# A change to a kernel

A Trainium2 kernel in raw Bass. Each change is traced through the code before it is run; then its result is given, and at the end why.

## The inputs

The reference program's inputs, by name, type and shape:

~~~text
x: float32 [4, 256, 128]
ctx_512: float32 [4, 512, 64]
g_xattn: float32 [2]
g_ffn: float32 [2]
L0_xattn_Wk: float32 [128, 128]
L0_xattn_bk: float32 [128]
L0_xattn_Wq: float32 [128, 128]
L0_xattn_bq: float32 [128]
L0_xattn_Wv: float32 [128, 128]
L0_xattn_bv: float32 [128]
L0_xattn_Wck: float32 [64, 128]
L0_xattn_bck: float32 [128]
L0_xattn_Wcq: float32 [128, 128]
L0_xattn_bcq: float32 [128]
L0_xattn_Wcv: float32 [64, 128]
L0_xattn_bcv: float32 [128]
L0_xattn_Wp: float32 [128, 128]
L0_xattn_bp: float32 [128]
L0_ffn_ln_gamma: float32 [128]
L0_ffn_ln_beta: float32 [128]
L0_ffn_fc1_q: int32 [128, 512]
L0_ffn_fc1_scales: float32 [1, 512]
L0_ffn_fc1_bias: float32 [512]
L0_ffn_fc2_q: int32 [512, 128]
L0_ffn_fc2_scales: float32 [4, 128]
L0_ffn_fc2_bias: float32 [128]
L1_xattn_Wq: float32 [128, 1024]
L1_xattn_Wk: float32 [64, 1024]
L1_xattn_Wv: float32 [64, 1024]
L1_xattn_Wo: float32 [1024, 128]
L1_xattn_bo: float32 [128]
L1_ffn_gate_w: float32 [16, 128]
L1_ffn_w1: float32 [16, 128, 512]
L1_ffn_w2: float32 [16, 512, 128]
~~~

## The kernel

This version passes the check below. Parts that the changes do not touch are left out, as marked.

~~~python
from contextlib import ExitStack
import concourse.bass as bass
from concourse import mybir
F32 = mybir.dt.float32
F32R = mybir.dt.float32r
BF16 = mybir.dt.bfloat16
I32 = mybir.dt.int32
U32 = mybir.dt.uint32
ALU = mybir.AluOpType
ACT = mybir.ActivationFunctionType
X = mybir.AxisListType.X
P = 128
B, T, C = 4, 256, 128
TC, CC = 512, 64
QT, KT = T // P, TC // P
H, D0, D1 = 16, 8, 64
G = 4
NG = H // G
FF = 512
FT = FF // P
E = 16
TILES = B * QT
CAP = int(1.25 * B * T / E)
CAP += CAP % 2
SLOTS = E * CAP
ST = SLOTS // P
EPS = 1e-5
NEG = -1e30
FAR = 1e6
# ... lines 30 to 37 left out
class Chain:
    def __init__(self, eng, sem):
        self.eng, self.sem, self.n = eng, sem, 0
    def __call__(self, ins):
        self.n += 1
        ins.then_inc(self.sem, 1)
        self.eng.wait_ge(self.sem, self.n)
def build(nc, x, ctx, ctxT, w0, columns, rows, fc_q, heads_w, w1, w2, out):
    place = [(nc.sbuf_base + 31) // 32 * 32]
    def sb(name, shape, dt=F32, at=None):
        size = 2 if dt == BF16 else 4
        for n in shape[1:]:
            size *= n
        offset = place[0] if at is None else at
        if at is None:
            place[0] += (size + 31) // 32 * 32
        return nc.alloc_sbuf_tensor_at(name, shape, dt, offset=offset)
    with ExitStack() as stack:
# ... lines 56 to 62 left out
        fc1b, gwT = cols[:, 9:9 + FT], cols[:, 9 + FT:9 + FT + E]
# ... lines 64 to 69 left out
        tg = sb("tg", [P, 4])
        ident = sb("ident", [P, P])
        identb = sb("identb", [P, P], BF16)
        causal = sb("causal", [P, P], BF16)
        tri = sb("tri", [P, P], BF16)
        pick_sum = sb("pick_sum", [P, 2, P])
        onesb = sb("onesb", [P, P], BF16)
        ones32 = sb("ones32", [P, 32])
        nd = sb("nd", [P, 2 * G])
        mhalf = sb("mhalf", [P, TILES])
        iota_i = sb("iota_i", [P, E], I32)
        iota_e = sb("iota_e", [P, E])
        x_all = sb("x_all", [P, TILES, C])
        KC_at = place[0]
        KC = sb("KC", [P, H, TC], F32R)
        KS_at = place[0]
        KS = sb("KS", [P, H, T], F32R)
        QS_at = place[0]
# ... lines 88 to 90 left out
        QH_at = place[0]
        QH = sb("QH", [P, H, T], F32R)
        QL = sb("QL", [ROWS, H, T], F32R)
        w2_all = sb("w2_all", [P, E, FT, C], at=QS_at)
        Pc_at = place[0]
# ... lines 96 to 98 left out
        w1_all = sb("w1_all", [P, E, FF], at=KC_at)
# ... lines 100 to 118 left out
        y = sb("y", [P, QT, C])
        xn1 = sb("xn1", [P, QT, C])
        tmp = sb("tmp", [P, QT, C])
        hi = sb("hi", [P, 3 * T], F32R)
        lo = sb("lo", [P, 3 * T], F32R)
        x1 = sb("x1", [P, QT, C])
# ... lines 125 to 131 left out
        R = sb("R", [P, 2, 2, T], at=OT_at)
# ... lines 133 to 135 left out
        Pz2_at = place[0]
        Pz2 = sb("Pz2", [P, 2, T])
        oT = sb("oT", [P, T], at=Pz2_at)
        stats = sb("stats", [P, TILES, 6])
# ... lines 140 to 167 stand in the diff
        drop = late("drop", [P, TILES])
        slot = late("slot", [P, TILES])
        slot_i = late("slot_i", [P, TILES], U32)
        assert place[0] <= nc.sbuf_usable_end, (place[0], nc.sbuf_usable_end)
        zrow = x1[:, 0, :]
        PS = stack.enter_context(nc.psum_tensor("PS", [P, 8, 512], F32))
        MX, STB, AV, MISC = 0, 2, 6, 7
        x_slots = nc.dram_tensor("x_slots", (SLOTS, C), F32)
# ... lines 176 to 178 left out
        y_slots = nc.dram_tensor("y_slots", (SLOTS, C), F32)
# ... lines 180 to 185 left out
        s_w1 = sem("s_w1")
# ... lines 187 to 215 left out
        TS = {n: sem(n) for n in t_names}
        s_back = [sem(f"s_back{t}") for t in range(TILES)]
        block = stack.enter_context(nc.Block())
        def end_of_batch(eng, key):
            eng.drain().then_inc(arrived, 1)
            if key == "pe":
                for _ in range(KEEP_WARM):
                    eng.matmul(PS[:, 4, 0:P], ident[:, :], ident[:, :], start=True, stop=True)
            eng.wait_ge(released[key], 1)
            eng.sem_clear(released[key])
        def r_rows(sp, g):
            sp.wait_ge(S["sum_sb"], g + 1)
            if g >= 2:
                sp.wait_ge(S[f"rinv_in{g % 2}"], 32 * (g // 2))
            sp.dma_start(r_dram[g % 2], rsum[0:P:32, :]).then_inc(S["rinv_out"], 16)
            sp.wait_ge(S["rinv_out"], 16 * (g + 1))
            if g >= 2:
                sp.wait_ge(S["un_ok"], g - 1)
            for i in range(2):
                sp.dma_start(R[D1 * i:D1 * i + D1, g % 2, :, :], r_dram[g % 2, i:G:2, :].partition_broadcast(D1)
                             ).then_inc(S[f"rinv_in{g % 2}"], 16)
        AB_BANKS = (0, 1, 4, 7, 0, 1)
        SPLIT = ((4, 0, 0, TC, 3), (2, 0, 0, T, 0), (2, T, T, T, 1), (3, 0, 2 * T, T, 2))
        PAIR_BANKS = (2, 3, 6)
# ... lines 240 to 245 stand in the diff
        @block.sync
        def _(sp):
            for half in range(2):
                sp.dma_start(cT[half * CC:half * CC + CC, :], ctxT[0]).then_inc(S["cT_in"], 16)
            sp.dma_start(x_all[:, :, :], x.rearrange("b (t p) c -> p (b t) c", p=P)).then_inc(s_x, 16)
            sp.dma_start(w0_sb[:, :, :], w0).then_inc(s_w0, 16)
            sp.dma_start(cols[:, :], columns).then_inc(s_cols, 16)
            sp.dma_start(bcast[:, :], rows[0:2 * C + 4].partition_broadcast(P)).then_inc(s_rows, 16)
            sp.dma_start(heads_sb[:, :, :], heads_w).then_inc(s_heads, 16)
            sp.dma_start(fcq[:, :, :], fc_q).then_inc(s_fcq, 16)
            sp.dma_start(fcs[:, :, :].rearrange("p a f -> p (a f)"),
                         rows[2 * C + 4:2 * C + 4 + 2 * FF].partition_broadcast(P)).then_inc(s_fcq, 16)
            sp.wait_ge(s_zrow, 1)
            sp.dma_start(x_slots[:, :].rearrange("(t p) c -> p t c", p=P),
                         zrow.unsqueeze(1).broadcast_to([P, ST, C])).then_inc(s_zslots, 16)
            def load_ctxT(b, s):
                for half in range(2):
                    sp.dma_start(cT[half * CC:half * CC + CC, :], ctxT[bass.ds(b, 1)].rearrange("o c k -> (o c) k")
                                 ).then_inc(S[s], 16)
            def load_ctx(b):
                sp.dma_start(ctx_sb[:, :, :],
                             ctx[bass.ds(b, 1)].rearrange("o (t p) c -> p (o t) c", p=P)).then_inc(S["ctx_in"], 16)
            def stack(dst, src, off, w, parts, s):
                for j, part in enumerate(parts):
                    sp.dma_start(dst[D0 * j:D0 * j + D0, :, :].bitcast(F32),
                                 src[part, :, off:off + w].rearrange("(h d) k -> d h k", d=D0)).then_inc(S[s], 16)
# ... lines 272 to 309 left out
            with sp.Fori(0, B - 1) as b:
# ... lines 311 to 315 left out
                r_rows(sp, 0)
                parts_x()
                stack_x()
                r_rows(sp, 1)
                r_rows(sp, 2)
# ... lines 321 to 331 stand in the diff
                sp.wait_ge(TS["t_ysb"], q + 1)
                sp.dma_start(y_slots[q * 4 * CAP:(q + 1) * 4 * CAP, :].rearrange("(e s) c -> s e c", s=CAP),
                             YB[:, 4 * q:4 * q + 4, :]).then_inc(TS["t_yw"], 16)
            for t in range(TILES):
                sp.wait_ge(TS["t_out"], t + 1)
                sp.dma_start(out[t // QT, (t % QT) * P:(t % QT + 1) * P, :], xm[:, t, :]).then_inc(TS["t_d"], 16)
            sp.wait_ge(TS["t_d"], 16 * TILES)
        @block.gpsimd
        def _(pool):
            link = Chain(pool, s_pool0)
            def diagonal(t, op, fill, base=0, step=-1, mult=1):
                return pool.affine_select(out=t[:, :], in_=t[:, :], compare_op=op, fill=fill, base=base,
                                          pattern=[[step, P]], channel_multiplier=mult)
            pool.memset(mhalf[:, :], -0.5)
            pool.memset(pick_sum[:, :, :], 0.0)
            link(pool.memset(ident[:, :], 0.0))
            diagonal(ident, ALU.not_equal, 1.0).then_inc(s_ones, 1)
# ... lines 349 to 351 left out
            link(pool.memset(tri[:, :], 1.0))
# ... lines 353 to 365 left out
            def rsqrt_next():
                pool.wait_ge(S["p_var"], 1)
                pool.tensor_tensor(rstd[:, QT:2 * QT], ve[:, QT:2 * QT], mhalf[:, 0:QT], ALU.pow).then_inc(S["p_rstd"], 1)
# ... lines 369 to 383 left out
            def rsqrt(n):
                pool.wait_ge(S["var"], n)
                pool.tensor_tensor(rstd[:, 0:QT], ve[:, 0:QT], mhalf[:, 0:QT], ALU.pow).then_inc(S["rstd_ok"], 1)
            def causal_weights():
                for g in range(NG):
                    pool.wait_ge(S["self_ok"], 2 * g + 2)
                    for a in (0, 2):
                        v = Ps[:, :, a * P:(a + 1) * P]
                        pool.affine_select(out=v, in_=v, compare_op=ALU.is_ge, fill=0.0, base=0,
# ... lines 393 to 395 left out
            def divide(g):
# ... lines 397 to 399 left out
                pool.tensor_tensor(u, u, R[:, g % 2, :, :], ALU.mult).then_inc(S["un_ok"], 1)
            def sum_tiles(g, c):
# ... lines 402 to 405 left out
                    pool.wait_ge(S["pz_ok"], n)
                pool.wait_ge(S["e1_ok"], n + 1)
                pool.tensor_tensor(Pz2[:, :, :].rearrange("p a b -> p (a b)"), Pc[:, c, 0:2 * T], Pc[:, c, 2 * T:4 * T], ALU.add
# ... lines 409 to 417 stand in the diff
                        elif (g, c) in DIVIDE_AFTER:
                            divide(DIVIDE_AFTER.index((g, c)))
            causal_weights()
# ... lines 421 to 423 left out
            with pool.Fori(0, B - 1) as b:
                causal_weights()
                attention1(True)
                clear(early)
                pool.wait_ge(S["o1_sb"], 1)
# ... lines 429 to 442 stand in the diff
                pool.indirect_dma_start(Yg[:, t, :], None, y_slots[:, :],
                                        bass.IndirectOffsetOnAxis(slot_i[:, t:t + 1], 0),
                                        bounds_check=SLOTS - 1, oob_is_err=False).then_inc(s_back[t], 16)
        @block.scalar
        def _(act):
            act.wait_ge(s_rows, 16)
            act.activation(tg[:, :], gates, ACT.Tanh).then_inc(s_tanh, 1)
            act.wait_ge(s_cols, 16)
            def high(n):
                bank, at, off, w, bias = SPLIT[n]
# ... lines 453 to 455 left out
                act.activation(hi[:, off:off + w], PS[:, bank, at:at + w], ACT.Identity, bias=b0_sb[:, bias:bias + 1]
                               ).then_inc(S["split_hi"], 1)
            def neg_max0(g, turned, n, done):
                act.wait_ge(S[turned], n)
                for q in (QS, QC):
                    act.activation(q[ONE0:END0, G * g:G * g + G, :],
                                   PS[0:2 * G, MISC, 0:T].unsqueeze(1).broadcast_to([2 * G, G, T]), ACT.Copy, scale=-1.0
# ... lines 463 to 479 left out
            def attention0():
                for g in range(NG):
                    for u in range(6):
                        n = 6 * g + u
                        act.wait_ge(S["st_ps"], n + 1)
                        bank = STB + 2 * (n % 2)
# ... lines 486 to 489 left out
                        else:
                            c = u - 1 if u < 3 else u - 2
                            act.activation(Pc[:, c, :], PS[:, bank:bank + 2, :].rearrange("p a b -> p (a b)"),
                                           ACT.Exp, scale=SCALE0).then_inc(S["exp_ok"], 1)
                    if g + 1 < NG:
                        neg_max0(g + 1, "mt_ps", g + 1, "mt_sb")
            def mlp(bank):
                for f in range(FT):
                    act.wait_ge(S["f_ps"], 2 * (f // 2) + 2)
                    h = PS[:, bank + f // 2, (f % 2) * T:(f % 2 + 1) * T]
# ... lines 500 to 506 left out
            def attention1(beside):
                for g in range(NG):
                    for c in range(G):
                        n = G * g + c
                        act.wait_ge(S["s1_ps"], n + 1)
# ... lines 512 to 517 stand in the diff
                        neg_max1(g + 1, "t1_ps", g + 1, "t1_sb")
                    if beside and g == 0:
                        high(0)
                    elif beside and g == 1:
# ... lines 522 to 539 left out
            end_of_batch(act, "act")
            with act.Fori(0, B - 1) as b:
                attention0()
                attention1(True)
# ... lines 544 to 551 stand in the diff
            for e in range(E):
                act.wait_ge(TS["t_h"], e + 1)
                if e >= 2:
                    act.wait_ge(TS["t_y"], e - 1)
                act.activation(hT[:, e % 2, :, :].rearrange("p f s -> p (f s)"), PS[:, e % 2, 0:FT * CAP],
                               ACT.Gelu_apprx_tanh).then_inc(TS["t_g"], 1)
        @block.tensor
        def _(pe):
            def mm(o, l, r, start=True, stop=True):
                return pe.matmul(o, l, r, start=start, stop=stop)
            pe.wait_ge(s_ones, 1)
            pe.wait_ge(s_w0, 16)
            def products_of_weights():
                pe.wait_ge(s_heads, 16)
                for n in range(NG + 2):
                    if n >= 4:
                        pe.wait_ge(s_ab_sb, n - 3)
                    bank = AB_BANKS[n]
                    if n < NG:
                        for c in range(G):
                            h = G * n + c
                            last = mm(PS[:, bank, c * P:(c + 1) * P].rearrange("p (a b) -> p a b", a=2), wqT_sb[:, h, :],
# ... lines 574 to 580 left out
            def project_ctx():
# ... lines 582 to 586 left out
                mm(PS[:, 4, :], w0_sb[:, 4, :], cT[:, :]).then_inc(S["ctx_ps"], 1)
# ... lines 588 to 590 left out
            def project_x():
                pe.wait_ge(S["p_xT_sb"], 1)
                for j in range(3):
                    mm(PS[:, 2 + j // 2, (j % 2) * T:(j % 2 + 1) * T], w0_sb[:, j, :], xnT_next[:, :]).then_inc(S["proj_ps"], 1)
# ... lines 595 to 609 left out
            def max_self(g, c, name="mx", n0=0):
                n, h = 3 * c, G * g + c
                bank = mx_slot(n0 + n, name + "_ok", 0)
# ... lines 613 to 617 left out
            def max_cross(g, c, t, name="mx", n0=0):
                n, h = 3 * c + 1 + t, G * g + c
                bank = mx_slot(n0 + n, name + "_ok", 0)
                mm(PS[:, bank, :], QC[0:ROWS, h, t * P:(t + 1) * P], KC[0:ROWS, h, :]).then_inc(S[name + "_ps"], 1)
# ... lines 622 to 641 left out
            pe.wait_ge(s_ab_sb, NG + 2)
# ... lines 643 to 646 left out
            def st_slot(n):
                if n >= 2:
                    full, part = divmod(n - 1, 6)
                    pe.wait_ge(S["self_ok"], 2 * full + (0, 1, 1, 1, 2, 2)[part])
                    if 4 * full + (0, 0, 1, 2, 2, 3)[part]:
                        pe.wait_ge(S["exp_ok"], 4 * full + (0, 0, 1, 2, 2, 3)[part])
                return STB + 2 * (n % 2)
            def st_self(g, j):
# ... lines 655 to 657 left out
                bank = st_slot(n)
# ... lines 659 to 663 left out
            def st_cross(g, c):
# ... lines 665 to 667 left out
                bank = st_slot(n)
# ... lines 669 to 698 left out
            def turn_out(g):
                pe.wait_ge(S["av_sb"], g + 1)
                pe.wait_ge(S["mt_sb"], 2 * min(g + 1, NG - 1))
# ... lines 702 to 728 left out
            def out_turn():
                pe.wait_ge(S["y_ok"], NG)
# ... lines 731 to 744 left out
            def mlp_down():
                pe.wait_ge(S["s_ok"], FT)
# ... lines 747 to 754 left out
            def max1(g, c, t, name="m1"):
# ... lines 756 to 758 left out
                mm(PS[:, MX + t, :], QH[:, G * g + c, t * P:(t + 1) * P], K1[:, :]).then_inc(S[name + "_ps"], 1)
            def turn_max1(g, beside):
                pe.wait_ge(S["m1_ok"], 8 * g)
                if g == 1:
                    if beside:
                        pe.wait_ge(S["ot_sb"], NG)
# ... lines 765 to 770 left out
            def st1(g, c, beside):
                n = G * g + c
                bank = st1_bank(n, beside)
                if g >= 1:
                    pe.wait_ge(S["t1_sb"], n - G + 1)
                if beside and n == 7:
                    pe.wait_ge(S["h_ok"], FT)
                elif n >= 2:
                    pe.wait_ge(S["e1_ok"], n if beside and n == 6 else n - 1)
                for k in range(KT):
                    o = PS[:, bank + k // 2, (k % 2) * T:(k % 2 + 1) * T]
                    mm(o, K1[:, k * P:(k + 1) * P], QH[:, n, :], stop=False)
                    last = mm(o, K2[:, k * P:(k + 1) * P], QL[0:ROWS, n, :], start=False)
                last.then_inc(S["s1_ps"], 1)
            def av1(g, between):
# ... lines 786 to 790 left out
                for c in range(0, G, 2):
                    for k in range(KT):
                        for i in range(2):
                            mm(PS[D1 * i:D1 * i + D1, AV, (c // 2) * T:(c // 2 + 1) * T], ctx_sb[:, k, :],
                               Pc[:, c + i, k * T:(k + 1) * T], start=(k == 0), stop=(k == KT - 1))
                    if between:
                        between.pop(0)()
                if g >= 1:
                    pe.wait_ge(S["sum_sb"], g)
                pe.wait_ge(S["t1_sb"], G * min(g + 1, NG - 1))
                pe.wait_ge(S["pz_ok"], G * (g + 1))
# ... lines 802 to 807 stand in the diff
                def maxima(g, c):
                    for s, n in bank0:
                        pe.wait_ge(S[s], n)
                    bank0.clear()
# ... lines 812 to 814 left out
                def take_bank0(step, s, n):
                    pe.wait_ge(S["m1_ok"], made[0] - 1)
                    step()
                    bank0.append((s, n))
                for g in range(NG):
                    for c in range(G):
                        for h in MAX1_BESIDE.get((g, c), ()):
                            maxima(g + 1, h)
                        if beside and (g, c) == (1, 0):
                            pe.wait_ge(S["p_xT_sb"], 1)
                        elif beside and (g, c) == (1, 1):
                            ctx_evacuated()
                        elif beside and (g, c) == (2, 1):
                            x_evacuated()
                        st1(g, c, beside)
                        if beside:
                            if (g, c) == (0, 0):
                                turn_out(NG - 1)
                            elif (g, c) == (0, 1):
                                take_bank0(out_turn, "xT_sb", 1)
                            elif (g, c) == (0, 2):
                                take_bank0(out_project, "o_sb", 1)
                            elif (g, c) == (1, 0):
                                take_bank0(mlp_turn, "xT_sb", 2)
                            elif (g, c) == (1, 1):
                                pe.wait_ge(S["e1_ok"], 5)
                                mlp_up(MLP_BANK)
                            elif (g, c) == (1, 3):
                                take_bank0(mlp_down, "z_sb", 1)
                            elif (g, c) == (2, 2):
                                take_bank0(heads_turn, "xT_sb", 3)
                            elif g == NG - 1:
# ... lines 847 to 852 stand in the diff
                    if beside and g == 0:
                        project_ctx()
                    elif beside and g == 1:
                        project_x()
            def divide_last():
                pe.wait_ge(S["sum_sb"], NG)
                for i in range(2):
                    last = mm(PS[:, 5, i * T:(i + 1) * T], pick_sum[:, i, :], rsum[:, :])
                last.then_inc(S["r_ps"], 1)
            def project_out1():
                for j in range(H // 2):
                    if j == H // 2 - 2:
                        pe.wait_ge(S["un_last"], 1)
                    elif j % 2 == 0:
                        pe.wait_ge(S["un_ok"], j // 2 + 1)
                    last = mm(PS[:, 4, 0:T], Ball[:, j, :], U[:, j, :], start=(j == 0), stop=(j == H // 2 - 1))
                last.then_inc(S["o1_ps"], 1)
            def turn_out1():
                pe.wait_ge(S["o1_sb"], 1)
                for t in range(QT):
                    last = pe.transpose(PS[:, 5, t * P:(t + 1) * P], oT[:, t * P:(t + 1) * P], ident[:, :])
# ... lines 874 to 889 left out
            def next_heads(beside):
# ... lines 891 to 895 left out
                pe.wait_ge(S["a1_sb" if beside else "av_sb"], NG)
# ... lines 897 to 938 left out
                next_heads(True)
                end_of_batch(pe, "pe")
            attention1(False)
# ... lines 942 to 971 stand in the diff
                pe.wait_ge(s_w1, 16 * (e + 1))
                for f in range(FT):
                    last = mm(PS[:, e % 2, f * CAP:(f + 1) * CAP], w1_all[:, e, f * P:(f + 1) * P],
                              XT[:, e * CAP:(e + 1) * CAP])
                last.then_inc(TS["t_h"], 1)
            def down(e):
                pe.wait_ge(TS["t_w2"], 16 * (e + 1))
                pe.wait_ge(TS["t_g"], e + 1)
                q = e // 4
                if q >= 2 and e % 4 == 0:
                    pe.wait_ge(TS["t_ysb"], q - 1)
                for f in range(FT):
                    last = mm(PS[0:CAP, 2 + q % 2, (e % 4) * C:(e % 4 + 1) * C], hT[:, e % 2, f, :], w2_all[:, e, f, :],
                              start=(f == 0), stop=(f == FT - 1))
                last.then_inc(TS["t_y"], 1)
            up(0)
            for e in range(E):
                if e + 1 < E:
                    up(e + 1)
                down(e)
        @block.vector
        def _(dve):
            dve.memset(zrow, 0.0).then_inc(s_zrow, 1)
            setup = Chain(dve, s_setup)
            dve.memset(KC[:, 0:H // 2, :].bitcast(F32), 0.0)
            link = Chain(dve, S["dchain"])
            def center(src, link, at=0):
                for t in range(QT):
                    i = dve.bn_stats(stats[:, at + t, :], src(t))
                link(i)
                for t in range(QT):
                    i = dve.bn_aggr(mv[:, at + t, :], stats[:, at + t, :])
                link(i)
                return dve.tensor_scalar(ve[:, at:at + QT], mv[:, at:at + QT, 1], EPS, None, ALU.add)
            def scaled(src, dst, at=0):
                for t in range(QT):
                    i = dve.tensor_scalar(dst[:, t, :], src(t), mv[:, at + t, 0:1], rstd[:, at + t:at + t + 1],
                                          ALU.subtract, ALU.mult)
# ... lines 1010 to 1015 left out
            def low(n):
                bank, at, off, w, bias = SPLIT[n]
# ... lines 1018 to 1020 left out
                dve.scalar_tensor_tensor(out=lo[:, off:off + w], in0=PS[:, bank, at:at + w], scalar=b0_sb[:, bias:bias + 1],
                                         in1=hi[:, off:off + w], op0=ALU.add, op1=ALU.subtract).then_inc(S["split_lo"], 1)
# ... lines 1023 to 1046 left out
            def first(t):
# ... lines 1048 to 1101 left out
            def out0(g, link):
# ... lines 1103 to 1109 left out
                dve.tensor_tensor(y[:, :, :].rearrange("p t (h d) -> p t h d", h=H)[:, :, G * g:G * g + G, :],
                                  yn[:, 0:QT, :, :], yn[:, QT:2 * QT, :, :], ALU.add).then_inc(S["y_ok"], 1)
# ... lines 1112 to 1115 left out
            def out_turned():
                dve.wait_ge(S["xT_ps"], 1)
                dve.tensor_scalar(yT[:, :], PS[:, MX, 0:T], bvsum[:, :], None, ALU.add).then_inc(S["xT_sb"], 1)
            def after_attention(x_tiles, link):
                dve.wait_ge(S["o_ps"], 1)
                o = PS[:, MX, 0:T].rearrange("p (t c) -> p t c", t=QT)
                dve.tensor_tensor(tmp[:, :, :], o, bp_sb.unsqueeze(1).broadcast_to([P, QT, C]), ALU.add).then_inc(S["o_sb"], 1)
# ... lines 1123 to 1137 left out
            def mlp():
                for f in range(FT):
                    dve.wait_ge(S["h_ok"], f + 1)
                    dve.scalar_tensor_tensor(out=th[:, f, :], in0=th[:, f, :], scalar=1.0, in1=fh[:, f, :],
                                             op0=ALU.add, op1=ALU.mult).then_inc(S["s_ok"], 1)
            def after_mlp(x_tiles, link):
# ... lines 1144 to 1149 left out
                link(dve.scalar_tensor_tensor(out=x1[:, :, :], in0=tmp[:, :, :], scalar=tg[:, 2:3], in1=x1[:, :, :],
                                              op0=ALU.mult, op1=ALU.add))
# ... lines 1152 to 1159 left out
            def maxima1(g, c, name="m1"):
                for t in range(QT):
                    n = 2 * (G * (g - 1) + c) + t if g else 2 * c + t
                    dve.wait_ge(S[name + "_ps"], n + 1)
                    dve.tensor_reduce(rmax1[:, g % 2, t, c:c + 1], PS[:, MX + t, :], X, ALU.max).then_inc(S[name + "_ok"], 1)
            def evac1(g, first=()):
                dve.wait_ge(S["a1_ps"], g + 1)
                dve.tensor_copy(U[:, 2 * g:2 * g + 2, :].rearrange("p a b -> p (a b)"), PS[:, AV, :]
                                ).then_inc(S["a1_sb"], 1)
                for step in first:
                    step()
# ... lines 1171 to 1176 stand in the diff
                        for h in MAX1_BESIDE.get((g, c), ()):
# ... lines 1178 to 1183 stand in the diff
                            elif (g, c) == (0, 1):
                                out_turned()
                            elif (g, c) == (0, 2):
                                after_attention(x_tiles, link)
                            elif (g, c) == (0, 3):
                                second_norm(link)
                            elif (g, c) == (1, 2):
                                mlp()
                            elif (g, c) == (1, 3):
                                after_mlp(x_tiles, link)
                            elif (g, c) == (2, 2):
                                heads_turned()
                    if g + 2 < NG:
# ... lines 1197 to 1200 left out
                    if beside and g == 0:
                        evac1(g, (mlp_in, tokens_next, context_next, mlp_turned))
                    elif beside and g == 1:
# ... lines 1204 to 1207 left out
            def low_heads(n):
                dve.wait_ge(S["qh_ok"], n + 1)
                dve.tensor_tensor(QL[0:CC, 2 * n:2 * n + 2, :],
                                  PS[0:CC, PAIR_BANKS[n % 3], :].rearrange("p (a b) -> p a b", a=2),
                                  QH[0:CC, 2 * n:2 * n + 2, :], ALU.subtract).then_inc(S["ql_ok"], 1)
            def divide_last():
                dve.wait_ge(S["r_ps"], 1)
                u = U[:, H // 2 - 2:H // 2, :].rearrange("p a b -> p (a b)")
                dve.tensor_tensor(u, u, PS[:, 5, :], ALU.mult).then_inc(S["un_last"], 1)
            def projected_out1():
                dve.wait_ge(S["o1_ps"], 1)
                dve.tensor_scalar(oT[:, :], PS[:, 4, 0:T], bo_sb, tg[:, 1:2], ALU.add, ALU.mult).then_inc(S["o1_sb"], 1)
            def after_attention1(x_tiles):
                dve.wait_ge(S["o1T_ps"], 1)
                return dve.tensor_tensor(x_tiles, PS[:, 5, 0:T].rearrange("p (t c) -> p t c", t=QT), x_tiles, ALU.add)
            def next_heads(beside, x_tiles):
                dve.wait_ge(S["kk_hi"], 2)
                dve.tensor_tensor(K1[CC:P, :], cT[CC:P, :], K1[CC:P, :], ALU.subtract).then_inc(S["kk_lo"], 1)
# ... lines 1226 to 1264 left out
            with dve.Fori(0, B - 1) as b:
                link = Chain(dve, S["dchain"])
                before = x_all[:, bass.ds(b * QT, QT), :]
                mine = x_all[:, bass.ds(b * QT + QT, QT), :]
                attention0(lambda t: x_all[:, bass.ds((b * QT + 2 * QT) % TILES + t, 1), :].rearrange("p o c -> p (o c)"), link)
                attention1(True, mine, link)
                next_heads(True, before)
                end_of_batch(dve, "dve")
# ... lines 1273 to 1318 stand in the diff
                dve.tensor_copy(XT[:, 512 * j:512 * j + w], PS[:, 4 + j, 0:w]).then_inc(TS["t_dTsb"], 1)
            for q in range(E // 4):
                dve.wait_ge(TS["t_y"], 4 * q + 4)
                dve.tensor_copy(YB[:, 4 * q:4 * q + 4, :].rearrange("p e c -> p (e c)"), PS[0:CAP, 2 + q % 2, :]
                                ).then_inc(TS["t_ysb"], 1)
            dve.wait_ge(TS["t_sc"], 16 * TILES)
            for t in range(TILES):
                dve.wait_ge(s_back[t], 16)
                dve.scalar_tensor_tensor(out=xm[:, t, :], in0=Yg[:, t, :], scalar=wgt[:, t:t + 1], in1=x_all[:, t, :],
                                         op0=ALU.mult, op1=ALU.add).then_inc(TS["t_out"], 1)
_OUT = (B, T, C)
def kernel(**inputs):
# ... lines 1331 to 1336 left out
    def heads(w):
        return w.reshape(w.shape[0], H, D1).transpose(2, 1, 0)
    w0 = np.zeros((P, 7, C), f32)
# ... lines 1340 to 1363 left out
~~~

## The check

Each version is built for the chip and then run in the instruction-level simulator with its race detector on. The run must end, and the outputs must be finite and agree with the reference within bounds. A version can fail by a data race, a semaphore race, a deadlock, NaN or inf, wrong values, a read of memory that it has not written, or a refusal by the build. The simulator fills memory that was never written with NaN and refuses most reads of bytes that still belong to an earlier tile.

## Change 1, to the kernel above

~~~diff
--- before.py
+++ after.py
@@ -140,28 +140,30 @@
         mv = sb("mv", [P, TILES, 2])
         ve = sb("ve", [P, TILES])
         rstd = sb("rstd", [P, TILES])
-        at = [QH_at]
-        def late(name, shape, dt=F32):
-            t = sb(name, shape, dt, at=at[0])
+        at = {"routing": KS_at, "experts": QH_at}
+        ends = {"routing": QS_at, "experts": Pc_at}
+        def late(name, shape, dt=F32, area="routing"):
+            t = sb(name, shape, dt, at=at[area])
             n = 4 if dt != BF16 else 2
             for k in shape[1:]:
                 n *= k
-            at[0] += (n + 31) // 32 * 32
-            assert at[0] <= Pc_at + 4 * G * KT * T, at[0] - Pc_at
+            at[area] += (n + 31) // 32 * 32
+            assert at[area] <= ends[area]
             return t
         xm = late("xm", [P, TILES, C])
         xmT = late("xmT", [P, TILES * P])
-        XD = late("XD", [P, ST, C])
-        XT = late("XT", [P, SLOTS])
-        hT = late("hT", [P, 2, FT, CAP])
-        YB = late("YB", [CAP, E, C])
-        Yg = late("Yg", [P, TILES, C])
+        XD = late("XD", [P, ST, C], area="experts")
+        XT = late("XT", [P, SLOTS], area="experts")
+        hT = late("hT", [P, 2, FT, CAP], area="experts")
+        YB = late("YB", [CAP, E, C], area="experts")
+        Yg = late("Yg", [P, TILES, C], area="experts")
         lmax = late("lmax", [P, TILES])
         eq = late("eq", [P, TILES, E])
         arg = late("arg", [P, TILES])
         pick = late("pick", [P, TILES, E])
         oh = late("oh", [P, TILES, E], BF16)
         ex = late("ex", [P, TILES, E])
+        rko = late("rko", [P, TILES, E])
         exs = late("exs", [P, TILES])
         wgt = late("wgt", [P, TILES])
         rk = late("rk", [P, TILES])
@@ -240,6 +242,7 @@
         def st1_bank(n, mlp):
             return STB + 2 * ((n + (mlp and n > 5)) % 2)
         MLP_BANK = STB
+        ROUTES = ((0, TILES - QT, (0, 1), 0, 1), (TILES - QT, TILES, (0,), 2, 3))
         DIVIDE_AFTER = ((2, 0), (3, 0), (3, 2))
         MAX1_BESIDE = {(0, 0): [0], (0, 1): [1], (0, 2): [2], (0, 3): [3], (1, 1): [2], (1, 3): [3],
                        (2, 1): [2], (2, 3): [3]}
@@ -321,11 +324,8 @@
                 stacked()
                 end_of_batch(sp, "sp")
             load_ctx(B - 1)
-            for e in range(E):
-                sp.dma_start(w1_all[:, e, :], w1[e]).then_inc(s_w1, 16)
-                sp.dma_start(w2_all[:, e, :, :], w2[e].rearrange("(f p) c -> p f c", p=P)).then_inc(TS["t_w2"], 16)
-                if e % 5 == 4:
-                    r_rows(sp, e // 5)
+            for g in range(NG - 1):
+                r_rows(sp, g)
             sp.wait_ge(TS["t_sc"], 16 * TILES)
             sp.dma_start(XD[:, :, :], x_slots[:, :].rearrange("(t p) c -> p t c", p=P)).then_inc(TS["t_xd"], 16)
             for q in range(E // 4):
@@ -409,9 +409,21 @@
                                    ).then_inc(S["pz_half"], 1)
                 pool.wait_ge(S["pz_half"], n + 1)
                 pool.tensor_tensor(Pz[:, c, :], Pz2[:, 0, :], Pz2[:, 1, :], ALU.add).then_inc(S["pz_ok"], 1)
+            def route_norm(part):
+                t0, t1 = ROUTES[part][0:2]
+                pool.wait_ge(TS["t_var"], part + 1)
+                pool.tensor_tensor(rstd[:, t0:t1], ve[:, t0:t1], mhalf[:, t0:t1], ALU.pow).then_inc(TS["t_rstd"], 1)
+            def scatter(part):
+                pool.wait_ge(TS["t_slot"], part + 1)
+                for t in range(*ROUTES[part][0:2]):
+                    pool.indirect_dma_start(x_slots[:, :], bass.IndirectOffsetOnAxis(slot_i[:, t:t + 1], 0),
+                                            xm[:, t, :], None, bounds_check=SLOTS - 1, oob_is_err=False
+                                            ).then_inc(TS["t_sc"], 16)
             def attention1(beside):
                 for g in range(NG):
                     for c in range(G):
+                        if not beside and (g, c) == (1, 0):
+                            route_norm(0)
                         sum_tiles(g, c)
                         if beside and (g, c) in ((0, 2), (0, 3), (1, 3)):
                             rsqrt({(0, 2): 1, (0, 3): 2, (1, 3): 3}[g, c])
@@ -429,14 +441,10 @@
                 clear(middle)
                 end_batch(final)
             attention1(False)
-            pool.wait_ge(TS["t_var"], 1)
-            pool.tensor_tensor(rstd[:, :], ve[:, :], mhalf[:, :], ALU.pow).then_inc(TS["t_rstd"], 1)
+            scatter(0)
+            route_norm(1)
             pool.memset(Yg[:, :, :], 0.0).then_inc(TS["t_yzero"], 1)
-            pool.wait_ge(TS["t_slot"], 1)
-            for t in range(TILES):
-                pool.indirect_dma_start(x_slots[:, :], bass.IndirectOffsetOnAxis(slot_i[:, t:t + 1], 0),
-                                        xm[:, t, :], None, bounds_check=SLOTS - 1, oob_is_err=False
-                                        ).then_inc(TS["t_sc"], 16)
+            scatter(1)
             pool.wait_ge(TS["t_yzero"], 1)
             pool.wait_ge(TS["t_yw"], 16 * (E // 4))
             for t in range(TILES):
@@ -512,6 +520,10 @@
                         bank = st1_bank(n, beside)
                         act.activation(Pc[:, c, :], PS[:, bank:bank + 2, :].rearrange("p a b -> p (a b)"),
                                        ACT.Exp, scale=SCALE1).then_inc(S["e1_ok"], 1)
+                        if not beside:
+                            act.dma_start(w1_all[:, n, :], w1[n]).then_inc(s_w1, 16)
+                            act.dma_start(w2_all[:, n, :, :], w2[n].rearrange("(f p) c -> p f c", p=P)
+                                          ).then_inc(TS["t_w2"], 16)
                         if beside and n == 5:
                             mlp(MLP_BANK)
                     if g + 1 < NG:
@@ -544,8 +556,9 @@
                 next_heads()
                 end_of_batch(act, "act")
             attention1(False)
-            act.wait_ge(TS["t_lm"], 1)
-            act.activation(ex[:, :, :], eq[:, :, :], ACT.Exp).then_inc(TS["t_ex"], 1)
+            for part, (t0, t1, _, _, _) in enumerate(ROUTES):
+                act.wait_ge(TS["t_lm"], part + 1)
+                act.activation(ex[:, t0:t1, :], eq[:, t0:t1, :], ACT.Exp).then_inc(TS["t_ex"], 1)
             act.activation(stats[:, 0, 0:1], cols[:, 0:1], ACT.Gelu_apprx_tanh)
             for j in range(2):
                 act.wait_ge(TS["t_dT"], j + 1)
@@ -802,6 +815,29 @@
                 for c in range(G):
                     last = mm(PS[32 * c:32 * c + 32, MISC, T:2 * T], ones32[:, :], Pz[:, c, :])
                 last.then_inc(S["a1_ps"], 1)
+            def turn_tokens(part):
+                t0, t1, banks, _, _ = ROUTES[part]
+                pe.wait_ge(TS["t_xm"], part + 1)
+                for t in range(t0, t1):
+                    j = t - t0
+                    last = pe.transpose(PS[:, banks[j // 4], (j % 4) * P:(j % 4 + 1) * P], xm[:, t, :], ident[:, :])
+                last.then_inc(TS["t_xT"], 1)
+            def logits(part):
+                t0, t1, _, bank, _ = ROUTES[part]
+                pe.wait_ge(TS["t_xTsb"], part + 1)
+                for t in range(t0, t1):
+                    last = mm(PS[:, bank, t * E:(t + 1) * E], xmT[:, t * P:(t + 1) * P], gwT)
+                last.then_inc(TS["t_lg"], 1)
+            def ranks(part):
+                t0, t1, _, _, bank = ROUTES[part]
+                pe.wait_ge(TS["t_oh"], part + 1)
+                rank = PS[:, bank, 0:TILES * E].rearrange("p (t e) -> p t e", e=E)
+                mm(rank[:, t0:t1, :], tri[:, :], oh[:, t0:t1, :], stop=False)
+                for t in range(t1 - 1):
+                    first = max(t + 1, t0)
+                    last = mm(rank[:, first:t1, :], onesb[:, :],
+                              oh[:, t, :].unsqueeze(1).broadcast_to([P, t1 - first, E]), start=False, stop=(t == t1 - 2))
+                last.then_inc(TS["t_rk"], 1)
             def attention1(beside):
                 bank0 = []
                 made = [0]
@@ -847,6 +883,8 @@
                                 if c == 0:
                                     stacked()
                                 max_next(c)
+                        elif g == NG - 1 and c != 2:
+                            (turn_tokens, logits, None, ranks)[c](0)
                     if g + 1 < NG:
                         turn_max1(g + 1, beside)
                     av1(g, [lambda h=h: maxima(g + 2, h) for h in range(2) if g + 2 < NG])
@@ -942,30 +980,15 @@
             divide_last()
             project_out1()
             turn_out1()
-            pe.wait_ge(TS["t_xm"], 1)
-            for t in range(TILES):
-                last = pe.transpose(PS[:, t // 4, (t % 4) * P:(t % 4 + 1) * P], xm[:, t, :], ident[:, :])
-                if t % 4 == 3:
-                    last.then_inc(TS["t_xT"], 1)
-            pe.wait_ge(TS["t_xTsb"], 2)
-            for t in range(TILES):
-                last = mm(PS[:, 2, t * E:(t + 1) * E], xmT[:, t * P:(t + 1) * P], gwT)
-            last.then_inc(TS["t_lg"], 1)
-            pe.wait_ge(TS["t_oh"], 1)
-            rank = PS[:, 3, 0:TILES * E].rearrange("p (t e) -> p t e", e=E)
-            mm(rank, tri[:, :], oh[:, :, :], stop=False)
-            for t in range(TILES - 1):
-                w = TILES - 1 - t
-                last = mm(rank[:, t + 1:TILES, :], onesb[:, :], oh[:, t, :].unsqueeze(1).broadcast_to([P, w, E]),
-                          start=False, stop=(t == TILES - 2))
-            last.then_inc(TS["t_rk"], 1)
+            turn_tokens(1)
+            logits(1)
+            ranks(1)
             pe.wait_ge(TS["t_xd"], 16)
             for t in range(ST):
                 last = pe.transpose(PS[:, 4 + t // 4, (t % 4) * P:(t % 4 + 1) * P], XD[:, t, :], ident[:, :])
                 if t % 4 == 3 or t == ST - 1:
                     last.then_inc(TS["t_dT"], 1)
             pe.wait_ge(TS["t_dTsb"], 3)
-            pe.wait_ge(TS["t_slot"], 1)
             def up(e):
                 if e >= 2:
                     pe.wait_ge(TS["t_g"], e - 1)
@@ -1171,6 +1194,63 @@
                 if g >= 1:
                     dve.wait_ge(S["rinv_out"], 16 * g)
                 dve.reciprocal(rsum[:, :], PS[:, MISC, T:2 * T]).then_inc(S["sum_sb"], 1)
+            route_link = Chain(dve, TS["t_chain"])
+            def route_center(part):
+                t0, t1 = ROUTES[part][0:2]
+                for t in range(t0, t1):
+                    i = dve.bn_stats(stats[:, t, :], x_all[:, t, :])
+                route_link(i)
+                for t in range(t0, t1):
+                    i = dve.bn_aggr(mv[:, t, :], stats[:, t, :])
+                route_link(i)
+                dve.tensor_scalar(ve[:, t0:t1], mv[:, t0:t1, 1], EPS, None, ALU.add).then_inc(TS["t_var"], 1)
+            def route_norm(part):
+                t0, t1 = ROUTES[part][0:2]
+                dve.wait_ge(TS["t_rstd"], part + 1)
+                for t in range(t0, t1):
+                    i = dve.tensor_scalar(xm[:, t, :], x_all[:, t, :], mv[:, t, 0:1], rstd[:, t:t + 1],
+                                          ALU.subtract, ALU.mult)
+                i.then_inc(TS["t_xm"], 1)
+            def route_turned(part):
+                t0, t1, banks, _, _ = ROUTES[part]
+                dve.wait_ge(TS["t_xT"], part + 1)
+                for j, bank in enumerate(banks):
+                    w = min(4, t1 - t0 - 4 * j) * P
+                    at = (t0 + 4 * j) * P
+                    i = dve.tensor_copy(xmT[:, at:at + w], PS[:, bank, 0:w])
+                i.then_inc(TS["t_xTsb"], 1)
+            def route_choose(part):
+                t0, t1, _, bank, _ = ROUTES[part]
+                n = t1 - t0
+                dve.wait_ge(TS["t_lg"], part + 1)
+                lg = PS[:, bank, t0 * E:t1 * E].rearrange("p (t e) -> p t e", e=E)
+                iota3 = iota_e[:, :].unsqueeze(1).broadcast_to([P, n, E])
+                route_link(dve.tensor_reduce(lmax[:, t0:t1], lg, X, ALU.max))
+                dve.tensor_tensor(eq[:, t0:t1, :], lg, lmax[:, t0:t1].unsqueeze(2).broadcast_to([P, n, E]), ALU.subtract
+                                  ).then_inc(TS["t_lm"], 1)
+                dve.wait_ge(TS["t_lm"], part + 1)
+                route_link(dve.tensor_scalar(pick[:, t0:t1, :], eq[:, t0:t1, :], 0.0, None, ALU.is_ge))
+                route_link(dve.tensor_tensor(pick[:, t0:t1, :], pick[:, t0:t1, :], iota3, ALU.mult))
+                route_link(dve.tensor_reduce(arg[:, t0:t1], pick[:, t0:t1, :], X, ALU.min))
+                dve.tensor_tensor(oh[:, t0:t1, :], arg[:, t0:t1].unsqueeze(2).broadcast_to([P, n, E]), iota3, ALU.is_equal
+                                  ).then_inc(TS["t_oh"], 1)
+            def route_slots(part):
+                t0, t1, _, _, bank = ROUTES[part]
+                a = slice(t0, t1)
+                dve.wait_ge(TS["t_ex"], part + 1)
+                route_link(dve.reduce_sum(exs[:, a], ex[:, a, :], X))
+                route_link(dve.reciprocal(wgt[:, a], exs[:, a]))
+                dve.tensor_scalar(wgt[:, a], wgt[:, a], tg[:, 3:4], None, ALU.mult)
+                dve.wait_ge(TS["t_oh"], part + 1)
+                dve.wait_ge(TS["t_rk"], part + 1)
+                rank = PS[:, bank, t0 * E:t1 * E].rearrange("p (t e) -> p t e", e=E)
+                route_link(dve.tensor_tensor(rko[:, a, :], rank, oh[:, a, :], ALU.mult))
+                route_link(dve.reduce_sum(rk[:, a], rko[:, a, :], X))
+                dve.tensor_scalar(drop[:, a], rk[:, a], float(CAP), FAR, ALU.is_gt, ALU.mult)
+                route_link(dve.scalar_tensor_tensor(out=slot[:, a], in0=arg[:, a], scalar=float(CAP), in1=rk[:, a],
+                                                    op0=ALU.mult, op1=ALU.add))
+                route_link(dve.tensor_scalar(slot[:, a], slot[:, a], float(E * CAP - 1), None, ALU.add))
+                dve.tensor_tensor(slot_i[:, a], slot[:, a], drop[:, a], ALU.add).then_inc(TS["t_slot"], 1)
             def attention1(beside, x_tiles, link):
                 for g in range(NG):
                     for c in range(G):
@@ -1178,6 +1258,11 @@
                             maxima1(g + 1, h)
                         if beside and g == NG - 1:
                             maxima0(0, c, "pmx", 0)
+                        if not beside:
+                            step = {(0, 1): route_center, (1, 1): route_norm, (3, 0): route_turned, (3, 1): route_choose,
+                                    (3, 3): route_slots}.get((g, c))
+                            if step:
+                                step(0)
                         if beside:
                             if (g, c) == (0, 0):
                                 out0(NG - 1, link)
@@ -1273,46 +1358,12 @@
             attention1(False, None, None)
             divide_last()
             projected_out1()
-            link = Chain(dve, TS["t_chain"])
-            link(after_attention1(x_all[:, TILES - QT:TILES, :]))
-            for t in range(TILES):
-                i = dve.bn_stats(stats[:, t, :], x_all[:, t, :])
-            link(i)
-            for t in range(TILES):
-                i = dve.bn_aggr(mv[:, t, :], stats[:, t, :])
-            link(i)
-            dve.tensor_scalar(ve[:, :], mv[:, :, 1], EPS, None, ALU.add).then_inc(TS["t_var"], 1)
-            dve.wait_ge(TS["t_rstd"], 1)
-            for t in range(TILES):
-                i = dve.tensor_scalar(xm[:, t, :], x_all[:, t, :], mv[:, t, 0:1], rstd[:, t:t + 1], ALU.subtract, ALU.mult)
-            i.then_inc(TS["t_xm"], 1)
-            for j in range(2):
-                dve.wait_ge(TS["t_xT"], j + 1)
-                dve.tensor_copy(xmT[:, 512 * j:512 * j + 512], PS[:, j, :]).then_inc(TS["t_xTsb"], 1)
-            dve.wait_ge(TS["t_lg"], 1)
-            lg = PS[:, 2, 0:TILES * E].rearrange("p (t e) -> p t e", e=E)
-            def over_e(a):
-                return a[:, :].unsqueeze(2).broadcast_to([P, TILES, E])
-            iota3 = iota_e[:, :].unsqueeze(1).broadcast_to([P, TILES, E])
-            link(dve.tensor_reduce(lmax[:, :], lg, X, ALU.max))
-            dve.tensor_tensor(eq[:, :, :], lg, over_e(lmax), ALU.subtract).then_inc(TS["t_lm"], 1)
-            dve.wait_ge(TS["t_lm"], 1)
-            link(dve.tensor_scalar(pick[:, :, :], eq[:, :, :], 0.0, None, ALU.is_ge))
-            link(dve.tensor_tensor(pick[:, :, :], pick[:, :, :], iota3, ALU.mult))
-            link(dve.tensor_reduce(arg[:, :], pick[:, :, :], X, ALU.min))
-            dve.tensor_tensor(oh[:, :, :], over_e(arg), iota3, ALU.is_equal).then_inc(TS["t_oh"], 1)
-            dve.wait_ge(TS["t_ex"], 1)
-            link(dve.reduce_sum(exs[:, :], ex[:, :, :], X))
-            link(dve.reciprocal(wgt[:, :], exs[:, :]))
-            link(dve.tensor_scalar(wgt[:, :], wgt[:, :], tg[:, 3:4], None, ALU.mult))
-            dve.wait_ge(TS["t_oh"], 1)
-            dve.wait_ge(TS["t_rk"], 1)
-            link(dve.tensor_tensor(ex[:, :, :], PS[:, 3, 0:TILES * E].rearrange("p (t e) -> p t e", e=E), oh[:, :, :], ALU.mult))
-            link(dve.reduce_sum(rk[:, :], ex[:, :, :], X))
-            link(dve.tensor_scalar(drop[:, :], rk[:, :], float(CAP), FAR, ALU.is_gt, ALU.mult))
-            link(dve.scalar_tensor_tensor(out=slot[:, :], in0=arg[:, :], scalar=float(CAP), in1=rk[:, :], op0=ALU.mult, op1=ALU.add))
-            link(dve.tensor_scalar(slot[:, :], slot[:, :], float(E * CAP - 1), None, ALU.add))
-            dve.tensor_tensor(slot_i[:, :], slot[:, :], drop[:, :], ALU.add).then_inc(TS["t_slot"], 1)
+            route_link(after_attention1(x_all[:, TILES - QT:TILES, :]))
+            route_center(1)
+            route_norm(1)
+            route_turned(1)
+            route_choose(1)
+            route_slots(1)
             for j in range(3):
                 w = min(512, SLOTS - 512 * j)
                 dve.wait_ge(TS["t_dT"], j + 1)
~~~

### Trace

1. Hunks in order.
   - Allocation: `late` gets two areas, "routing" from `KS_at` to `QS_at` and "experts" from `QH_at` to `Pc_at`; new tile `rko`.
   - New `ROUTES`: part 0 is tiles 0..5 with turn banks (0,1), logits bank 0, rank bank 1; part 1 is tiles 6..7 with banks (0,), 2, 3.
   - SP: loses the w1/w2 loads, keeps `r_rows`.
   - Pool: `route_norm`, `scatter`; norm 0 at (1,0); tail reordered.
   - ACT: issues w1/w2 loads after each exp of `attention1(False)`; exp over `ex` in two parts.
   - PE: `turn_tokens`, `logits`, `ranks`, at (3,0), (3,1), (3,3); tail calls part 1; `t_slot` wait removed.
   - DVE: six route helpers, five of them used at (0,1), (1,1), (3,0), (3,1), (3,3), all of them or their like again in the tail.

2. Space. KS is 16*256*4 = 16384 bytes. Routing needs xm 4096, xmT 4096, eq, pick, ex and rko at 512 each, oh 256, and small tiles of 32: about 10.7 KB, so its assert holds. CAP = 80, SLOTS = 1280, ST = 10. Experts: XD 5120 + XT 5120 + hT 2560 + YB 8192 + Yg 4096 = 25088. QH and QL reserve 16384 each, 32768 in all. Holds. w1_all is 32768 bytes, exactly KC, so it stops at `KS_at`; w2_all is 32768 from `QS_at`, and the experts area starts at `QH_at`.

3. Is KS dead when xm is first written, at (1,1) of `attention1(False)`? KS is filled by `stack_x()` and read by `max_next` on PE in the g == 3 part of the last loop trip. PE calls `stacked()` first, and SP calls `stacked()` before `end_of_batch`. PE and SP then each drain and wait for `released`, so those accesses precede the tail. `KS_at` has no other printed use, so a left-out line may alias it. A buffer live in attention1 would already collide in `attention1(True)`, where `stack_x()` fills KS after `r_rows(sp, 0)`. Nothing printed reads KS in the tail.

4. Is anything in the experts area written while QH or QL is still read? Yg is memset after `route_norm(1)`, which waits `t_var` 2. DVE raises that after `after_attention1`, behind `o1T_ps`, hence after every `st1`. XD waits for `t_sc` 128; XT, hT and YB come later. Closed.

5. Are x_all tiles 0..5 final at (0,1)? The last trip has b = 2 and `before` = tiles 4,5, updated in `next_heads(True, before)`. `mine` is 6,7. Only 6,7 await `after_attention1`, and they belong to part 1. Closed.

6. Norm handshake. DVE (0,1) writes stats, mv and ve[0:6], `t_var` = 1. Pool waits for it before `sum_tiles(1,0)`; DVE (0,1) needs only the maxima that PE issues at its own (0,1). Pool writes rstd[0:6], `t_rstd` = 1; DVE waits at (1,1). Pool reaches (1,0) after four `sum_tiles` fed by exps 1..4, which need no DVE step from (1,1) on. PE `av1(0)` wants `pz_ok` 4, given before pool's new wait. No cycle.

7. Banks 0 and 1 at (3,0): can DVE still be reducing maxima there? The last maxima of group 3 are issued at (2,3). `turn_max1(3)` waits `m1_ok` 8*3 = 24, all of groups 1..3. None is issued for g = 3, and `av1` has an empty list at g = 2 and 3. The Trainium skill says two engines on one bank and quadrant at once collide; this wait separates them.

8. Part 0 ladder. PE (3,0): `st1`, then transposes t = 0..3 into bank 0 and 4,5 into bank 1, `t_xT` 1. DVE (3,0) copies w = 512 at 0, then w = 256 at 512, incrementing on the second; the VectorE queue is strict FIFO, so bank 0 is free as well. PE (3,1): logits into bank 0, columns 0..95. DVE (3,1) reads them and raises `t_lm` 1, `t_oh` 1. PE (3,3): ranks into bank 1. DVE (3,3) waits `t_ex` 1 and `t_rk` 1.

9. Does the `t_ex` wait close a loop? ACT issues that exp only after all of `attention1(False)`. Exp n = 15 needs `st1(3,3)`, which PE issues before `ranks(0)`. Reuse of Pc can need `av1(2)` and pool sums, and `divide(2)` needs `sum_sb` 3. `evac1(2)` comes before DVE (3,0), and PE's `av1(2)` before PE (3,0). ACT needs nothing from DVE (3,3) or later. Then `evac1(3)` waits `av1(3)`, which follows `ranks(0)`, satisfied by `t_oh` 1. No printed wait leads back.

10. Rank arithmetic. Part 0: tri on 0..5, then t = 0..4 onto first = t+1, stop at t = 4. Part 1: tri on 6..7 with start, t = 0..5 onto 6..7, t = 6 onto 7, stop at 6. Tile 7 gets 0..6, as before. The start clears bits of bank 3 only, where no other group is open. Column ranges t*E agree with the reads at t0*E.

11. Unlinked DVE writes. The scaled `wgt` and `drop` have no link. After each come linked DVE instructions: `rko` after wgt, `slot` twice after drop. Their completion in a FIFO engine covers the earlier one, and the DVE wait precedes `slot_i`. The warning that DRAIN does not protect read-after-write is met by those waits. The in-place wgt read follows a linked reciprocal.

12. Part 1 banks. Turning uses bank 0, last read by DVE in choose(0), before `t_xm` 2. Logits use bank 2 and ranks bank 3, last read by ACT exps; `av1(3)` consumed Pc from those. ACT's dummy Gelu writes stats[:,0,0:1] after `t_lm` 2, after `route_center(0)`.

13. Removed `pe.wait_ge(TS["t_slot"], 1)`. It protected bank 3 from `down`. `t_dTsb` 3 is raised by DVE copies after `route_slots(1)`, and `t_xd` follows `t_sc` 128, which follows `t_slot` 2. Banks 0 and 1 for `up` have earlier last readers. Closed.

14. Weight loads on ACT: n runs 0..15 = E-1, one w1 and one w2 each, so counts reach 256. KC, QS and QC readers and `neg_max0` writes precede the barrier. ACT is an HWDGE issuer with no cast. Waits of 16*(e+1) on one semaphore with several DMAs in flight are weak on silicon by the Trainium skill's DMA page. The former SP loads had the same two semaphores, targets and issue order on one queue, and the checker accepted them; only the issuing engine differs. A small risk remains. SP's `r_rows` g = 0,1,2 matches e = 4,9,14.

15. Scatters: six then two increments, total 128, the only value waited for. xm tiles 6,7 and slot_i columns 6,7 are disjoint from part 0's in-flight reads. The final xm writes wait for 128. The wait on `s_zslots` is in left-out lines, and the diff removes none.

16. No fault found. The riskiest new access is the transposes into banks 0,1 at (3,0), closed by `m1_ok` 24 in `turn_max1(3)`; next is xm over KS, closed by the batch barrier. The forecast is a pass, with residual risk in left-out lines.

Verdict before the run: it passes the check (chance of passing: 86 in 100).

### Result

The version failed with a semaphore race.

~~~text
SemaphoreRace: PE (I-3241) waits for semaphore $106 s_w1 >= 16, which can be met by Activation (I-1160) (incremented it to 16) and also by Activation (I-1235) (incremented it to 256): on hardware the wait may pass after either.
~~~

## Trying a fix

PE waits in `up(0)` for `s_w1` >= 16. Activation's load of `w1[0]` brings the count to 16 and its load of `w1[15]` to 256; nothing waits between them. A DMA spreads over several engines, so later loads' increments can supply the 16 while part of `w1[0]` is missing. Step 14 saw this weakness, but took SP's success as cover. There, the `XD` load followed every weight load on the same queue, and PE waited for `t_xd` before `up(0)`; that likely ordered all their increments before the wait. The added `act.dma_start` lines move the loads to another queue and lose this. `down` has the same slip with `t_w2`. Each wait must count all `E` loads; one semaphore per expert would also serve, but needs many more semaphores.

~~~diff
--- before.py
+++ after.py
@@ -993,5 +993,5 @@
                 if e >= 2:
                     pe.wait_ge(TS["t_g"], e - 1)
-                pe.wait_ge(s_w1, 16 * (e + 1))
+                pe.wait_ge(s_w1, 16 * E)
                 for f in range(FT):
                     last = mm(PS[:, e % 2, f * CAP:(f + 1) * CAP], w1_all[:, e, f * P:(f + 1) * P],
@@ -999,5 +999,5 @@
                 last.then_inc(TS["t_h"], 1)
             def down(e):
-                pe.wait_ge(TS["t_w2"], 16 * (e + 1))
+                pe.wait_ge(TS["t_w2"], 16 * E)
                 pe.wait_ge(TS["t_g"], e + 1)
                 q = e // 4
~~~

Each semaphore receives exactly 16 increments of 16, so 256 is reached only when every load has landed, and no uncounted increment remains. The old waits for e = 15 already used 256. Activation issues all loads in `attention1(False)` without needing `up` or `down`, so no wait cycle arises. No space or semaphore is added. The remaining risk is a second fault hidden behind this one, perhaps in the two-part routing or left-out lines. Chance of passing: 88 in 100.

The patched version passed the check.

The run confirms that full counts remove the reported race; the patched version was not run on a chip. The patch cures the fault for `s_w1` and `t_w2`, though no run tested either line alone. It gives up starting early experts while later weights load. "Nothing waits between them" is false: Activation waits for `s1_ps` before each exp, but no printed wait orders a later load's increments after those of `w1[0]`. "Likely" marks the explanation of SP's pass as unproven.

## Why change 1 failed

For a wait for at least a count, an increment that it did not count is safe when it is ordered after the wait or after the increments that it counted; this is a rule of the check. The increments of the loads of `w1[1]` to `w1[15]` come after neither: in the printed lines Activation issues them without waiting for PE's `up(0)` or for an earlier load to land.

A chip could meet the fault too: the Trainium skill's DMA page says that, with DMAs in flight sharing a semaphore, a later one's early engine completions can fill the count. `up(0)` could then read stale `w1_all`.

The trace in hindsight. Step 14 met the cause and dismissed it. It called the 16*(e+1) waits "weak on silicon" but closed with "only the issuing engine differs. A small risk remains." It assumed that the old acceptance carried over, though the issuing queue was the changed fact. Asking which wait puts PE's partial-count wait after all the increments, or what orders the later ones behind the first, would have found no answer in the printed code. The DMA page's advice of one semaphore per in-flight slot already warned against a partial count on a shared semaphore.

Step 16's "No fault found" is therefore false, and it names the wrong riskiest access. These figures of steps 2, 7 and 15 hold when recounted: 10752 bytes for routing (step 2's "about 10.7 KB"), 25088 for experts, `m1_ok` 24, `t_sc` 128.

To carry over. When DMA loads that share one semaphore move to another issuing engine, recheck each wait for a partial count: what made it safe before may have depended on the old queue. With several such DMAs in flight and nothing else to order them, only the full total shows that a given one has landed.
